# A change to a kernel

A Trainium2 kernel in raw Bass. Each change is traced through the code before it is run; then its result is given, and at the end why.

## The kernel

This version passes the check below. Parts that the changes do not touch are left out, as marked.

~~~python
import math
from contextlib import ExitStack
import concourse.bass as bass
from concourse import mybir
P = 128
F32 = mybir.dt.float32
F32R = mybir.dt.float32r
BF16 = mybir.dt.bfloat16
I32 = mybir.dt.int32
U32 = mybir.dt.uint32
ALU = mybir.AluOpType
ACT = mybir.ActivationFunctionType
AX = mybir.AxisListType
EPS = 1e-5
SLOPE = 0.01
CUTOFF = 5.0
H = 256
HEADS = 4
DH = H // HEADS
R = 64
LOT = 10
GROUP = 4
SPAN = P * GROUP
BLOCK_TILES = 16
BLOCK = P * BLOCK_TILES
class Turns:
    KINDS = {"now": (1, 1), "next": (2, 1), "after": (3, 1),
             "now16": (16, 16), "next16": (32, 16),
             "tiles": (LOT, LOT), "tiles_before": (0, LOT)}
    def __init__(self, eng, name, kinds):
        self.eng, self.kinds = eng, kinds.split()
        self.now, self.next, self.after, self.now16, self.next16, self.tiles, self.tiles_before = (
            eng.alloc_register(f"{name}_{x}") if x in self.kinds else None
            for x in ("now", "next", "after", "now16", "next16", "tiles", "tiles_before"))
# ... lines 35 to 40 left out
                 "tiles": self.tiles, "tiles_before": self.tiles_before}
        return [(every[kind], kind) for kind in self.kinds]
    def tile(self, j):
        return self.eng.snap(self.tiles, min_val=LOT) + (j + 1)
    def tile_before(self, j):
        return self.eng.snap(self.tiles_before, min_val=0) + (j + 1)
    def reach(self, j):
        self.eng.reg_add(self.reached, self.tiles, j + 1)
        return self.reached
    def reach_before(self, j):
        self.eng.reg_add(self.reached, self.tiles_before, j + 1)
        return self.reached
    def step(self):
        for register, kind in self.registers():
            self.eng.reg_add(register, register, self.KINDS[kind][1])
def gnn_kernel(nc, x, src_tiles, dst_tiles, edge_weight_tiles, src_first, dst_first, attr_groups, n_edges,
               weight, attn_l, attn_r, ln_g, ln_b, wqkv_t, bqkv, wo_t, bo, wd_t, bd, out):
    N = x.shape[0]
    BLOCKS = src_tiles.shape[1] // BLOCK_TILES
    TILES = -(-N // (P * LOT)) * LOT
    NP = TILES * P
    assert NP >= N + P, "a window that starts at the last node stays in the tables"
    LOTS = TILES // LOT
    FULL, REST = N // P, N % P
    TAB = H + 2 * HEADS
    MASKED = BLOCKS * BLOCK - n_edges
    xt_tab = nc.dram_tensor("xt_tab", (NP, TAB), F32, kind="Internal").ap()
    q_tab = nc.dram_tensor("q_tab", (NP, 2 * H), F32, kind="Internal").ap()
    kv_tab = nc.dram_tensor("kv_tab", (NP, 2 * H), F32, kind="Internal").ap()
    sum_tab = nc.dram_tensor("sum_tab", (NP, H), F32, kind="Internal").ap()
    with ExitStack() as top:
        def keep(name, shape, dt):
            return top.enter_context(nc.sbuf_tensor(name, shape, dt))
        x_sb = keep("x_sb", [P, TILES, H], F32)
        ident = keep("ident", [P, P], F32)
# ... lines 76 to 80 left out
        wo = keep("wo", [P, 2, H], F32)
        bo_rep = keep("bo_rep", [P, H], F32)
# ... lines 83 to 90 left out
        with nc.cleanup_on_exit(), ExitStack() as ctx:
            def sb(name, shape, dt):
                return ctx.enter_context(nc.sbuf_tensor(name, shape, dt))
            def psum(name, shape, dt):
                return ctx.enter_context(nc.psum_tensor(name, shape, dt))
            def sem(name):
                return nc.alloc_semaphore(name=name)
# ... lines 98 to 114 left out
            spread = sb("spread", [P, BLOCKS], F32)
# ... lines 116 to 122 left out
            turned_ps = psum("turned_ps", [P, 2, 512], F32)
# ... lines 124 to 135 left out
            go = sem("go")
            angle_ready, sine_ready, bd_zero = sem("angle_ready"), sem("sine_ready"), sem("bd_zero")
            landed, stored = ([sem(f"{n}{j}") for j in range(LOT)] for n in ("landed", "stored"))
            turned, turned_copied, projected, projected_copied, out_free = (
                sem(n) for n in ("turned", "turned_copied", "projected", "projected_copied", "out_free"))
            with nc.Block() as block:
                @block.sync
                def _(sp):
                    sp.dma_start(w_ext[:, :, 0:H], weight.rearrange("(k p) n -> p k n", p=P)).then_inc(w_landed, 16)
                    sp.dma_start(attn[:, 0, :], attn_l.rearrange("h d -> (h d)").partition_broadcast(P)).then_inc(w_landed, 16)
                    sp.dma_start(attn[:, 1, :], attn_r.rearrange("h d -> (h d)").partition_broadcast(P)).then_inc(w_landed, 16)
                    sp.wait_ge(zero_ready, 1)
                    turn = Turns(sp, "sp_project", "now16 tiles")
                    sp.sem_inc(out_free, LOT)
                    def release(j):
                        sp.wait_ge(stored[j], turn.now16)
                        sp.sem_inc(out_free, 1)
                    with sp.Fori(0, LOTS) as lot:
                        sp.dma_start(sum_tab[bass.ds(lot * (LOT * P), LOT * P), :].rearrange("(i p) c -> p i c", p=P),
                                     zeros[:].unsqueeze(1).broadcast_to([P, LOT, H])).then_inc(sums_zeroed, 16)
                        for j in range(LOT):
                            reached = turn.reach(j)
                            sp.wait_ge(go, 1)
                            sp.wait_ge(projected_copied, reached)
                            sp.dma_start(xt_tab[bass.ds(lot * (LOT * P) + j * P, P), :], xt_out[:, j, :]).then_inc(stored[j], 16)
                            if j >= 4:
                                release(j - 4)
                        for j in range(LOT - 4, LOT):
                            release(j)
                        turn.step()
                    sp.wait_ge(sums_zeroed, 16 * LOTS)
                @block.gpsimd
                def _(pool):
# ... lines 169 to 185 left out
                    def load(row, j, rows):
                        reached = turn.reach_before(j)
# ... lines 188 to 195 left out
                    for j in range(LOT):
                        first = ((LOTS - 1) * LOT + j) * P
                        if first < N:
                            rows = min(P, N - first)
                            load(slice(first, first + rows), j, rows)
                @block.scalar
                def _(act):
# ... lines 203 to 232 left out
                    nc.scalar.copy(wd_bias[R:P, :], bd_raw[R:P, :]).then_inc(wd_rounded, 1)
                    act.wait_ge(angle_ready, 1)
                    nc.scalar.activation(phase[:], wrapped[:], ACT.Sin, bias=half_pi[:], scale=-math.pi / CUTOFF).then_inc(sine_ready, 1)
# ... lines 236 to 238 left out
                def _(pe):
                    pe.wait_ge(ident_ready, 2)
                    turn = Turns(pe, "pe_project", "now16 tiles tiles_before")
                    pe.sem_inc(turned, LOT)
                    pe.sem_inc(projected, LOT)
                    def turn_tile(j, lands):
                        if lands:
                            pe.wait_ge(landed[j], turn.now16)
                        wait_slot(pe, turned_copied, j, turn)
                        for k in range(2):
                            last = nc.tensor.transpose(turned_ps[:, j % 2, k * P:(k + 1) * P], x_in[:, j, k * P:(k + 1) * P], ident[:])
                        last.then_inc(turned, 1)
                    def lot_products(lands):
                        turn_tile(0, lands[0])
                        for j in range(LOT):
                            if j + 1 < LOT:
                                turn_tile(j + 1, lands[j + 1])
                            pe.wait_ge(turned_copied, turn.tile(j))
# ... lines 257 to 272 left out
                def _(dve):
# ... lines 274 to 282 left out
                    for a in range(2):
                        for k in range(2):
                            last = nc.vector.tensor_tensor(w_attn[:, a, k, :], w_ext[:, k, 0:H], attn[:, a, :], ALU.mult)
                    then(last)
                    for a in range(2):
                        for k in range(2):
                            last = nc.vector.tensor_reduce(w_ext[:, k, H + a * HEADS:H + (a + 1) * HEADS],
                                                           w_attn[:, a, k, :].rearrange("p (h d) -> p h d", h=HEADS), AX.X, ALU.add)
# ... lines 291 to 298 left out
                    nc.vector.tensor_scalar(ends[:, 0, :], ends[:, 0, :], -1.0, None, ALU.mult).then_inc(ends_ready, 1)
# ... lines 300 to 307 left out
                    then(nc.vector.tensor_scalar(turns_i[:], dist[:], 0.5 / CUTOFF, None, ALU.mult))
                    then(nc.vector.tensor_copy(wrapped[:], turns_i[:]))
                    then(nc.vector.scalar_tensor_tensor(out=wrapped[:], in0=wrapped[:], scalar=-2 * CUTOFF, in1=dist[:], op0=ALU.mult, op1=ALU.add))
                    then(nc.vector.scalar_tensor_tensor(out=wrapped[:], in0=wrapped[:], scalar=-1.0, in1=wrapped[:], op0=ALU.mult, op1=ALU.max))
                    then(nc.vector.tensor_scalar(wrapped[:], wrapped[:], -CUTOFF, None, ALU.add))
                    nc.vector.scalar_tensor_tensor(out=wrapped[:], in0=wrapped[:], scalar=-1.0, in1=wrapped[:], op0=ALU.mult, op1=ALU.max).then_inc(angle_ready, 1)
                    dve.wait_ge(bias_done, 2)
                    nc.vector.tensor_tensor(bias_qkv[:, 0:512], bias_ps[0][:], bqkv_rep[:, 0:512], ALU.add)
                    nc.vector.tensor_tensor(bias_qkv[:, 512:768], bias_ps[1][:, 0:256], bqkv_rep[:, 512:768], ALU.add)
                    for k in range(2):
                        nc.vector.tensor_scalar(wqkv[:, k, :], wqkv[:, k, :], ln_cols[:, 0, k:k + 1], None, ALU.mult)
                    dve.wait_ge(all_ready, 1)
                    nc.vector.tensor_scalar(window_f[:], all_ends[:, 0, :], -1.0, None, ALU.mult)
                    then(nc.vector.tensor_tensor(spread[:], all_ends[:, 1, :], all_ends[:, 0, :], ALU.add))
                    nc.vector.tensor_copy(walk[:, 1, :], window_f[:])
                    then(nc.vector.tensor_copy(spread_i[:], spread[:]))
                    then(nc.vector.tensor_single_scalar(spread_i[:], spread_i[:], 7, ALU.arith_shift_right))
                    nc.vector.tensor_scalar(walk[:, 0, :], spread_i[:], 1, None, ALU.add)
                    then(nc.vector.tensor_copy(spread[:], spread_i[:]))
                    then(nc.vector.tensor_reduce(further[:], spread[:], AX.X, ALU.add))
                    nc.vector.tensor_scalar(total[:], further[:], float(BLOCKS), None, ALU.add)
                    dve.wait_ge(iota_ready, 2)
                    nc.vector.tensor_copy(steps[:], steps_i[:])
                    nc.vector.tensor_copy(iota[:], iota_i[:].unsqueeze(2).broadcast_to([P, P, GROUP]))
                    turn = Turns(dve, "dve_project", "tiles tiles_before")
                    dve.sem_inc(projected_copied, LOT)
                    with dve.Fori(0, LOTS):
                        for j in range(LOT):
                            dve.wait_ge(projected, turn.tile(j))
                            dve.wait_ge(out_free, turn.tile_before(j))
                            nc.vector.tensor_copy(xt_out[:, j, :], xt_ps[:, j % 2, 0:TAB]).then_inc(projected_copied, 1)
                        turn.step()
                    dve.wait_ge(wd_rounded, 3)
                    nc.vector.tensor_tensor(wd_hi_lo[R:P, :], wd_raw[R:P, :], wd_hi_lo[R:P, :], ALU.subtract)
                    nc.vector.tensor_tensor(wd_bias[96:97, :], bd_raw[96:97, :], wd_bias[96:97, :], ALU.subtract)
                    dve.wait_ge(sine_ready, 1)
                    then(nc.vector.tensor_scalar(phase[:], phase[:], -0.5, 0.5, ALU.mult, ALU.add))
                    nc.vector.tensor_tensor(cut[:], cut[:], phase[:], ALU.mult)
        layer0(nc, dict(
            x_sb=x_sb, ident=ident, wqkv=wqkv, bias_qkv=bias_qkv, first_idx=first_idx,
            xt_tab=xt_tab, q_tab=q_tab, kv_tab=kv_tab, TILES=TILES, LOTS=LOTS, TAB=TAB))
        edge_stage(nc, dict(
            ident_bf=ident_bf, iota=iota, steps=steps, src_tiles=src_tiles, dst_f=dst_f, cut=cut, window_f=window_f, walk=walk, total=total,
# ... lines 351 to 357 stand in the diff
    else:
        eng.wait_ge(group, turn.tile_before(LOT - 2 + j))
class Scope:
    def __init__(self, nc, ctx, prefix):
        self.nc, self.ctx, self.prefix = nc, ctx, prefix
    def sb(self, name, shape, dt):
        return self.ctx.enter_context(self.nc.sbuf_tensor(self.prefix + name, shape, dt))
    def psum(self, name, shape, dt):
        return self.ctx.enter_context(self.nc.psum_tensor(self.prefix + name, shape, dt))
    def sem(self, name):
        return self.nc.alloc_semaphore(name=self.prefix + name)
    def sems(self, name, n):
        return [self.sem(f"{name}{j}") for j in range(n)]
def layer0(nc, shared):
    x_sb, ident, wqkv, bias_qkv, first_idx = (shared[n] for n in ("x_sb", "ident", "wqkv", "bias_qkv", "first_idx"))
    xt_tab, q_tab, kv_tab, TILES, LOTS, TAB = (shared[n] for n in ("xt_tab", "q_tab", "kv_tab", "TILES", "LOTS", "TAB"))
    with nc.cleanup_on_exit(), ExitStack() as ctx:
        scope = Scope(nc, ctx, "l0_")
        sb, psum, sem, sems = scope.sb, scope.psum, scope.sem, scope.sems
# ... lines 377 to 386 left out
        stats = sb("stats", [P, LOT, 6], F32)
        mean_var = sb("mean_var", [P, LOT, 2], F32)
        inverse = sb("inverse", [P, LOT], F32)
        rstd = sb("rstd", [P, LOT], F32)
        shift = sb("shift", [P, LOT], F32)
        summed = sb("summed", [P, LOT, H], F32)
# ... lines 393 to 397 left out
        turned_ps = psum("turned_ps", [P, 2, 512], F32)
        q_ps = psum("q_ps", [P, 2, 512], F32)
        kv_ps = psum("kv_ps", [P, 2, 2 * H], F32)
        src_landed, dst_landed = sems("src_landed", LOT), sems("dst_landed", LOT)
        idx_ready = sems("idx_ready", 2)
        scored, leaked, topped, centred, exped, totalled, inverted, alpha_ready = (
            sem(n) for n in ("scored", "leaked", "topped", "centred", "exped", "totalled", "inverted", "alpha_ready"))
        weighed_ready, mixed_ready, sum_ready, stat_ready, x1_ready, stat2_ready, normed_ready = (
            sem(n) for n in ("weighed", "mixed", "sum", "stat", "x1", "stat2", "normed_ready"))
        var_ready, inverse_ready, rstd_ready, shift_ready, var2_ready, inverse2_ready, rstd2_ready, shift2_ready = (
            sem(n) for n in ("var_ready", "inverse_ready", "rstd_ready", "shift_ready", "var2_ready", "inverse2_ready", "rstd2_ready", "shift2_ready"))
        padded, padded2 = sem("padded"), sem("padded2")
        turned, turned_copied, q_done, kv_done, q_copied, q_high, q_low, kv_copied, out_free = (
            sem(n) for n in ("turned", "turned_copied", "q_done", "kv_done", "q_copied", "q_high", "q_low", "kv_copied", "out_free"))
        stored, stored2 = sems("stored", LOT), sems("stored2", LOT)
        go = sem("go")
        with nc.Block() as block:
            @block.gpsimd
            def _(pool):
                turn = Turns(pool, "pool_l0", "now next tiles_before")
                pool.sem_inc(go, 1)
                for s in idx_ready:
                    pool.sem_inc(s, 1)
                def copy_indices(end, lot):
                    nc.gpsimd.tensor_copy(idx[:, end, :], first_idx[:, end, bass.ds(lot * LOT, LOT)]).then_inc(idx_ready[end], 1)
                    pool.wait_ge(go, 1)
                    pool.wait_ge(idx_ready[end], turn.next)
                with pool.Fori(0, LOTS) as lot:
                    pool.wait_ge(scored, turn.now)
                    copy_indices(0, lot)
                    for j in range(LOT):
                        pool.indirect_dma_start(by_src[:, j, :], None, xt_tab,
                                                bass.IndirectOffsetOnAxis(ap=idx[:, 0, j:j + 1], axis=0)).then_inc(src_landed[j], 16)
                    pool.wait_ge(weighed_ready, turn.tile_before(LOT - 1))
                    copy_indices(1, lot)
                    for j in range(LOT):
                        reached = turn.reach_before(j)
                        pool.wait_ge(go, 1)
                        pool.wait_ge(weighed_ready, reached)
                        pool.indirect_dma_start(by_dst[:, j, :], None, xt_tab,
                                                bass.IndirectOffsetOnAxis(ap=idx[:, 1, j:j + 1], axis=0)).then_inc(dst_landed[j], 16)
                    turn.step()
            @block.sync
            def _(sp):
                turn = Turns(sp, "sp_l0", "now16 tiles")
                sp.sem_inc(out_free, 2 * LOT)
                def release(j):
                    sp.wait_ge(stored[j], turn.now16)
                    sp.wait_ge(stored2[j], turn.now16)
                    sp.sem_inc(out_free, 1)
                with sp.Fori(0, LOTS) as lot:
                    for j in range(LOT):
                        reached = turn.reach(j)
                        sp.wait_ge(go, 1)
                        sp.wait_ge(q_low, reached)
                        sp.dma_start(q_tab[bass.ds(lot * (LOT * P) + j * P, P), :], q_out[:, j, :].bitcast(F32)).then_inc(stored[j], 16)
                        reached = turn.reach(j)
                        sp.wait_ge(go, 1)
                        sp.wait_ge(kv_copied, reached)
                        sp.dma_start(kv_tab[bass.ds(lot * (LOT * P) + j * P, P), :], kv_out[:, j, :]).then_inc(stored2[j], 16)
                        if j >= 4:
                            release(j - 4)
                    for j in range(LOT - 4, LOT):
                        release(j)
                    turn.step()
            @block.tensor
            def _(pe):
                turn = Turns(pe, "pe_l0", "tiles tiles_before")
                pe.sem_inc(turned, LOT)
                pe.sem_inc(q_done, LOT)
                pe.sem_inc(kv_done, 2 * LOT)
                with pe.Fori(0, LOTS) as lot:
                    def turn_tile(j):
                        pe.wait_ge(normed_ready, turn.tile(j))
                        wait_slot(pe, turned_copied, j, turn)
                        for k in range(2):
                            last = nc.tensor.transpose(turned_ps[:, j % 2, k * P:(k + 1) * P], normed[:, j, k * P:(k + 1) * P], ident[:])
                        last.then_inc(turned, 1)
                    turn_tile(0)
                    for j in range(LOT):
                        if j + 1 < LOT:
                            turn_tile(j + 1)
                        pe.wait_ge(turned_copied, turn.tile(j))
                        wait_slot(pe, q_copied, j, turn)
                        for k in range(2):
                            last = nc.tensor.matmul(q_ps[:, j % 2, 0:H], normed_t[:, j % 2, k * P:(k + 1) * P], wqkv[:, k, 0:H],
                                                    start=(k == 0), stop=(k == 1))
                        last.then_inc(q_done, 1)
                        wait_slot(pe, kv_copied, j, turn)
                        for k in range(2):
                            last = nc.tensor.matmul(kv_ps[:, j % 2, :], normed_t[:, j % 2, k * P:(k + 1) * P], wqkv[:, k, H:3 * H],
                                                    start=(k == 0), stop=(k == 1))
                        last.then_inc(kv_done, 1)
                    turn.step()
            @block.scalar
            def _(act):
# ... lines 494 to 498 left out
                def copy_turned(j):
                    act.wait_ge(turned, turn.tile_before(j))
                    if j >= 2:
                        act.wait_ge(kv_done, turn.tile(j - 2))
                    else:
                        act.wait_ge(kv_done, turn.tile_before(LOT - 2 + j))
                    nc.scalar.copy(normed_t[:, j % 2, :], turned_ps[:, j % 2, 0:H]).then_inc(turned_copied, 1)
# ... lines 506 to 512 left out
                def root(inverses, scales):
                    act.wait_ge(inverses, turn.next)
                    nc.scalar.activation(rstd[:], inverse[:], ACT.Sqrt).then_inc(scales, 1)
                def first_norm(lot):
                    root(inverse_ready, rstd_ready)
                    act.wait_ge(shift_ready, turn.next)
                    for j in range(LOT):
                        nc.scalar.activation(x_sb[:, bass.ds(lot * LOT + j, 1), :].rearrange("p a c -> p (a c)"), summed[:, j, :], ACT.Identity,
                                             bias=shift[:, j:j + 1], scale=rstd[:, j:j + 1]).then_inc(x1_ready, 1)
                def second_norm(lot):
                    root(inverse2_ready, rstd2_ready)
                    act.wait_ge(shift2_ready, turn.next)
                    for j in range(LOT):
                        reached = turn.reach_before(j)
                        act.wait_ge(go, 1)
                        act.wait_ge(turned, reached)
                        nc.scalar.activation(normed[:, j, :],
                                             x_sb[:, bass.ds(lot * LOT + j, 1), :].rearrange("p a c -> p (a c)"), ACT.Identity,
                                             bias=shift[:, j:j + 1], scale=rstd[:, j:j + 1]).then_inc(normed_ready, 1)
# ... lines 532 to 553 left out
            def _(dve):
# ... lines 555 to 596 left out
                def mix(lot, lagged):
                    for i in range(LOT + 4):
# ... lines 599 to 617 left out
                        if 0 <= i - 4 < LOT:
                            j = i - 4
                            reached = turn.reach(j)
# ... lines 621 to 626 left out
                def front(lot, lagged):
# ... lines 628 to 634 left out
                    for i in range(LOT + 1):
                        if i < LOT:
                            reached = turn.reach(i)
# ... lines 638 to 640 left out
                        if i >= 1:
                            reached = turn.reach(i - 1)
# ... lines 643 to 667 left out
        self.cur, self.prev, self.prev2, self.now16, self.next16, self.now32, self.late32 = (
            eng.alloc_register(f"{name}_{x}") if x in self.kinds else None
            for x in ("cur", "prev", "prev2", "now16", "next16", "now32", "late32"))
# ... lines 671 to 683 left out
    def step(self):
        for register, kind in self.registers():
            self.eng.reg_add(register, register, self.KINDS[kind][1])
def edge_stage(nc, shared):
    ident_bf, iota, steps, src_tiles, dst_f, cut, window_f, walk, total, wd_hi_lo, wd_bias = (
        shared[n] for n in ("ident_bf", "iota", "steps", "src_tiles", "dst_f", "cut", "window_f", "walk", "total", "wd_hi_lo", "wd_bias"))
    q_tab, kv_tab, sum_tab, attr_groups, NP, N, BLOCKS = (
        shared[n] for n in ("q_tab", "kv_tab", "sum_tab", "attr_groups", "NP", "N", "BLOCKS"))
    G = GROUP
    GROUPS = BLOCK_TILES // G
    HALF = BLOCK_TILES // 2
    with nc.cleanup_on_exit(), ExitStack() as ctx:
        scope = Scope(nc, ctx, "e_")
        sb, psum, sem, sems = scope.sb, scope.psum, scope.sem, scope.sems
# ... lines 698 to 712 left out
        sums = sb("sums", [P, H], F32)
# ... lines 714 to 720 left out
        stored, prior_landed, all_stored = sem("stored"), sem("prior_landed"), sem("all_stored")
        high_ready, low_ready, hot_ready, turned, hot_t_ready = (
# ... lines 723 to 726 left out
        silu_dot_ready, attn_ready, summed = (sems(n, GROUPS) for n in ("silu_dot_ready", "attn_ready", "summed"))
        place_ready, cut_ready, sums_ready = sem("place_ready"), sem("cut_ready"), sem("sums_ready")
        go, ones_step, pool_ready, dve_ready = sem("go"), sem("ones_step"), sem("pool_ready"), sem("dve_ready")
# ... lines 730 to 743 left out
        with nc.Block() as block:
            @block.sync
            def _(sp):
# ... lines 747 to 750 left out
                def load_attr(c, t):
                    sp.wait_ge(go, 1)
                    sp.wait_ge(low_ready[c], visit.prev)
                    part = attr_groups[bass.ds(t * (GROUPS * R) + c * R, R), :]
# ... lines 755 to 761 left out
                def rows_of(register):
                    row = nc.s_assert_within(sp.snap(register), 0, NP - P,
# ... lines 764 to 799 left out
            def _(pool):
                visit = Visits(pool, "pool_e", "now16")
                pool.sem_inc(go, 1)
                def gather(k):
                    pool.indirect_dma_start(kv[:, k, :], None, kv_tab,
                                            bass.IndirectOffsetOnAxis(ap=idx[:, k:k + 1], axis=0)).then_inc(kv_landed[k // G][k % G // 2], 16)
                def gather_half(half):
                    pool.wait_ge(go, 1)
                    pool.wait_ge(idx_landed[half], visit.now16)
                    for k in range(half * HALF, (half + 1) * HALF):
                        gather(k)
                nc.gpsimd.memset(idx[:], 0).then_inc(ones_step, 1)
                nc.gpsimd.memset(low[:].bitcast(F32), 0.0).then_inc(ones_step, 1)
                pool.wait_ge(ones_step, 2)
                nc.gpsimd.memset(low[64:65, :, :].bitcast(F32), 1.0).then_inc(ones_step, 1)
                pool.wait_ge(ones_step, 3)
                nc.gpsimd.memset(low[96:97, :, :].bitcast(F32), 1.0).then_inc(pool_ready, 1)
                pool.wait_ge(pool_ready, 1)
                for k in range(2 * G, BLOCK_TILES, 2):
                    gather(k)
                with pool.Fori(0, all_visits(pool)):
                    gather_half(0)
                    gather_half(1)
                    visit.step()
            @block.tensor
            def _(pe):
# ... lines 826 to 840 left out
                def gates(c, p):
# ... lines 842 to 845 left out
                    for k in (2 * p, 2 * p + 1):
                        cols = slice(k * P, (k + 1) * P)
# ... lines 848 to 889 left out
            def _(act):
# ... lines 891 to 909 left out
                def weigh(c):
# ... lines 911 to 914 left out
                    else:
                        act.wait_ge(summed[c - 1], visit.prev)
# ... lines 917 to 920 left out
                def copy_hot(c):
                    act.wait_ge(turned[c], visit.cur)
                    act.wait_ge(q_done[slot(c, 2)][1], visit.of(c, 2))
                    nc.scalar.copy(hot_t[:, c % 2, :, :], hot_ps[:, 0:G, :]).then_inc(hot_t_ready[c], 1)
# ... lines 925 to 942 left out
            def _(dve):
# ... lines 944 to 950 left out
                dve.sem_inc(place_ready, 2)
                dve.sem_inc(cut_ready, 2)
                dve.sem_inc(sums_ready, 1)
# ... lines 954 to 960 left out
                def gate_rows(c, p):
# ... lines 962 to 964 left out
                    nc.vector.tensor_tensor(gated[:, pair(s, p), :], kv[:, pair(s, p), :], gate_ps[:, 2 * p:2 * p + 2, :],
                                            ALU.mult).then_inc(gated_ready[s][p], 1)
                def dot_rows(c, p):
# ... lines 968 to 971 left out
                    for k in (2 * p, 2 * p + 1):
                        rows = gated[:, s * G + k, 0:H]
                        last = nc.vector.tensor_tensor_reduce(rows, rows, q_ps[:, k, :], 1.0, 0.0,
                                                              ALU.mult, ALU.add, dot[:, s * G + k:s * G + k + 1])
                    last.then_inc(dotted[s][p], 1)
                def attend(c):
                    s = slot(c, 3)
                    cols = slice(s * G, (s + 1) * G)
# ... lines 980 to 982 left out
                    nc.vector.tensor_tensor(attn[:, cols], silu_dot[:, cols], cut_now[:, cols], ALU.mult).then_inc(attn_ready[s], 1)
# ... lines 984 to 989 left out
                def low_attr(c):
                    dve.wait_ge(high_ready[c], visit.cur)
                    nc.vector.tensor_tensor(low[0:R, c % 2, :], attr[0:R, c, :], high[0:R, c % 2, :], ALU.subtract).then_inc(low_ready[c], 1)
                def take_sums():
                    dve.wait_ge(stored, visit.now16)
                    dve.wait_ge(go, 1)
                    dve.wait_ge(prior_landed, visit.now16)
                    dve.wait_ge(summed[GROUPS - 1], visit.prev)
                    nc.vector.tensor_tensor(sums[:], sum_ps[:, 0:H], prior[:], ALU.add).then_inc(sums_ready, 1)
                dve.wait_ge(dve_ready, 1)
                dve.wait_ge(pool_ready, 1)
                with dve.Fori(0, BLOCKS) as t:
                    n = visits(dve, t)
                    with dve.Fori(0, n) as r:
                        for c in range(GROUPS):
                            gate_rows(c, 0)
                            if c == 0:
                                dve.wait_ge(hot_ready[GROUPS - 1], visit.prev)
                                nc.vector.tensor_scalar(place[:], dst_f[:, bass.ds(t * BLOCK_TILES, BLOCK_TILES)], window_f[:, bass.ds(t, 1)],
                                                        steps[:, bass.ds(r, 1)], ALU.subtract, ALU.subtract).then_inc(place_ready, 1)
                                dot_rows(c, 0)
                                one_hot(c)
                            else:
                                one_hot(c)
                                dot_rows(c, 0)
                            gate_rows(c, 1)
                            attend(c)
                            low_attr(c)
                            if c == GROUPS - 1:
                                take_sums()
                            dot_rows(c, 1)
                            if c == 2:
                                dve.wait_ge(attn_ready[GROUPS - 1], visit.prev)
                                nc.vector.tensor_copy(cut_now[:], cut[:, bass.ds(t * BLOCK_TILES, BLOCK_TILES)]).then_inc(cut_ready, 1)
                        visit.step()
                for c in range(GROUPS - 1):
                    if c < 2:
                        gate_rows(c, 0)
                    attend(c)
                    if c < 2:
                        dot_rows(c, 0)
                        gate_rows(c, 1)
# ... lines 1032 to 1190 stand in the diff
    import concourse.bacc as bacc
    import numpy as np
    from concourse.bass_utils import run_bass_kernel_spmd
    x = np.ascontiguousarray(x)
    n_nodes, n_edges = x.shape[0], len(src)
    blocks = -(-n_edges // BLOCK)
    tiles = -(-n_nodes // (P * LOT)) * LOT
    def by_tile(values):
        values = np.asarray(values)
        whole = values[:(blocks - 1) * BLOCK].reshape(blocks - 1, BLOCK_TILES, P)
        last = values[n_edges - BLOCK:].reshape(1, BLOCK_TILES, P)
        return np.ascontiguousarray(np.concatenate([whole, last]).transpose(2, 0, 1).reshape(P, blocks * BLOCK_TILES))
    def by_group(values):
        values = np.asarray(values)
        whole = values[:(blocks - 1) * BLOCK].reshape(-1, SPAN, R)
        last = values[n_edges - BLOCK:].reshape(-1, SPAN, R)
        return np.ascontiguousarray(np.concatenate([whole, last]).transpose(0, 2, 1).reshape(-1, SPAN))
    def first_edges(values):
        return np.ascontiguousarray(np.asarray(values)[:tiles * P].reshape(tiles, P).T)
    def columns(values):
# ... lines 1211 to 1229 left out
    result = run_bass_kernel_spmd(nc, [{f"{n}_dram": v for n, v in arrays.items()}], core_ids=[0])
    return result.results[0]["out_dram"]
~~~

## The check

Each version is built for the chip and then run in the instruction-level simulator with its race detector on. The run must end, and the outputs must be finite and agree with the reference within bounds. A version can fail by a data race, a semaphore race, a deadlock, NaN or inf, wrong values, a read of memory that it has not written, or a refusal by the build. The simulator fills memory that was never written with NaN and refuses most reads of bytes that still belong to an earlier tile.

## Change 1, to the kernel above

~~~diff
--- before.py
+++ after.py
@@ -351,7 +351,7 @@
             wd_hi_lo=wd_hi_lo, wd_bias=wd_bias, q_tab=q_tab, kv_tab=kv_tab, sum_tab=sum_tab, attr_groups=attr_groups,
             NP=NP, N=N, BLOCKS=BLOCKS))
         output_stage(nc, dict(
-            x_sb=x_sb, ident=ident, wo=wo, bo_rep=bo_rep, sum_tab=sum_tab, out=out, TILES=TILES, LOTS=LOTS, N=N))
+            x_sb=x_sb, ident=ident, wo=wo, bo_rep=bo_rep, sum_tab=sum_tab, out=out, N=N))
 def wait_slot(eng, group, j, turn):
     if j >= 2:
         eng.wait_ge(group, turn.tile(j - 2))
@@ -1032,159 +1032,164 @@
                         dot_rows(c, 1)
                 take_sums()
 def output_stage(nc, shared):
-    x_sb, ident, wo, bo_rep, sum_tab, out, TILES, LOTS, N = (
-        shared[n] for n in ("x_sb", "ident", "wo", "bo_rep", "sum_tab", "out", "TILES", "LOTS", "N"))
+    x_sb, ident, wo, bo_rep, sum_tab, out, N = (
+        shared[n] for n in ("x_sb", "ident", "wo", "bo_rep", "sum_tab", "out", "N"))
+    COUNT = -(-N // P)
+    SLOTS = 3
+    LOW_ROW = 32
+    BIAS_ROWS = 64
+    C = 6
+    def cut_up(sizes):
+        parts, at = [], 0
+        while at < COUNT:
+            size = min(sizes[min(len(parts), len(sizes) - 1)], COUNT - at)
+            parts.append(range(at, at + size))
+            at += size
+        return parts
+    pieces = cut_up((1, 1, 2, 4, 8))
+    whole = (COUNT - 3) // C
+    chunks = cut_up((C,) * whole + (2,))
+    piece_of = {t: i for i, part in enumerate(pieces) for t in part}
     with nc.cleanup_on_exit(), ExitStack() as ctx:
         scope = Scope(nc, ctx, "o_")
         sb, psum, sem, sems = scope.sb, scope.psum, scope.sem, scope.sems
-        sums = sb("sums", [P, LOT, H], F32)
-        sums_t = sb("sums_t", [P, 2, 2 * P], F32)
-        summed = sb("summed", [P, LOT, H], F32)
-        stats = sb("stats", [P, LOT, 6], F32)
-        mean_var = sb("mean_var", [P, LOT, 2], F32)
-        padded_var = sb("padded_var", [P, LOT], F32)
-        inverse = sb("inverse", [P, LOT], F32)
-        rstd = sb("rstd", [P, LOT], F32)
-        shift = sb("shift", [P, LOT], F32)
-        result = sb("result", [P, LOT, H], F32)
+        sums = sb("sums", [P, COUNT, H], F32)
+        sums_t = sb("sums_t", [P, SLOTS, 2 * P], F32)
+        stats = sb("stats", [P, COUNT, 6], F32)
+        mean_var = sb("mean_var", [P, COUNT, 2], F32)
+        padded_var = sb("padded_var", [P, COUNT], F32)
+        inverse = sb("inverse", [P, COUNT], F32)
+        rstd = sb("rstd", [P, COUNT], F32)
+        shift = sb("shift", [P, COUNT], F32)
+        bias_rows = sb("bias_rows", [BIAS_ROWS, H], F32R)
+        ones_rows = sb("ones_rows", [BIAS_ROWS, P], F32R)
         turned_ps = psum("turned_ps", [P, 2, 512], F32)
-        out_ps = psum("out_ps", [P, 2, 512], F32)
-        landed, stored, go = sems("landed", LOT), sems("stored", LOT), sem("go")
-        turned, turned_copied, done, biased, sum_ready, stat_ready, result_ready, result_free = (
-            sem(n) for n in ("turned", "turned_copied", "done", "biased", "sum_ready", "stat_ready", "result_ready", "result_free"))
+        out_ps = psum("out_ps", [P, SLOTS, 512], F32)
+        landed, stored = sems("landed", len(pieces)), sem("stored")
+        rows_zero, rows_high, rows_ready = sem("rows_zero"), sem("rows_high"), sem("rows_ready")
+        turned, turned_copied, done, sum_ready, stat_ready, result_ready = (
+            sem(n) for n in ("turned", "turned_copied", "done", "sum_ready", "stat_ready", "result_ready"))
         var_ready, padded, inverse_ready, rstd_ready, shift_ready = (
             sem(n) for n in ("var_ready", "padded", "inverse_ready", "rstd_ready", "shift_ready"))
+        def span(part):
+            return slice(part[0], part[-1] + 1)
         with nc.Block() as block:
             @block.sync
             def _(sp):
-                turn = Turns(sp, "sp_o", "tiles_before")
-                with sp.Fori(0, LOTS) as lot:
-                    for j in range(LOT):
-                        reached = turn.reach_before(j)
-                        sp.wait_ge(go, 1)
-                        sp.wait_ge(turned, reached)
-                        sp.dma_start(sums[:, j, :], sum_tab[bass.ds(lot * (LOT * P) + j * P, P), :]).then_inc(landed[j], 16)
-                    turn.step()
-            @block.gpsimd
-            def _(pool):
-                turn = Turns(pool, "pool_o", "now16 tiles")
-                pool.sem_inc(go, 1)
-                pool.sem_inc(result_free, 2 * LOT)
-                def store(row, j, rows):
-                    reached = turn.reach(j)
-                    pool.wait_ge(go, 1)
-                    pool.wait_ge(result_ready, reached)
-                    pool.dma_start(out[row, :], result[0:rows, j, :]).then_inc(stored[j], 16)
-                def release(j):
-                    pool.wait_ge(stored[j], turn.now16)
-                    pool.sem_inc(result_free, 1)
-                with pool.Fori(0, LOTS - 1) as lot:
-                    for j in range(LOT):
-                        store(bass.ds(lot * (LOT * P) + j * P, P), j, P)
-                        if j >= 3:
-                            release(j - 3)
-                    for j in range(LOT - 3, LOT):
-                        release(j)
-                    turn.step()
-                for j in range(LOT):
-                    first = ((LOTS - 1) * LOT + j) * P
-                    if first < N:
-                        rows = min(P, N - first)
-                        store(slice(first, first + rows), j, rows)
-                for j in range(LOT):
-                    if ((LOTS - 1) * LOT + j) * P < N:
-                        pool.wait_ge(stored[j], 16 * LOTS)
+                for i, part in enumerate(pieces):
+                    sp.dma_start(sums[:, span(part), :],
+                                 sum_tab[part[0] * P:(part[-1] + 1) * P, :].rearrange("(i p) c -> p i c", p=P)).then_inc(landed[i], 16)
+                for t in range(COUNT):
+                    rows = min(P, N - t * P)
+                    sp.wait_ge(result_ready, t + 1)
+                    sp.dma_start(out[t * P:t * P + rows, :], sums[0:rows, t, :]).then_inc(stored, 16)
+                sp.wait_ge(stored, 16 * COUNT)
             @block.tensor
             def _(pe):
-                turn = Turns(pe, "pe_o", "now16 tiles tiles_before")
-                pe.sem_inc(turned, LOT)
-                pe.sem_inc(done, LOT)
-                def turn_tile(j):
-                    pe.wait_ge(landed[j], turn.now16)
-                    wait_slot(pe, turned_copied, j, turn)
+                def turn_tile(t):
+                    if t in (part[0] for part in pieces):
+                        pe.wait_ge(landed[piece_of[t]], 16)
+                    if t >= 2:
+                        pe.wait_ge(turned_copied, t - 1)
                     for k in range(2):
-                        last = nc.tensor.transpose(turned_ps[:, j % 2, k * P:(k + 1) * P], sums[:, j, k * P:(k + 1) * P], ident[:])
+                        last = nc.tensor.transpose(turned_ps[:, t % 2, k * P:(k + 1) * P], sums[:, t, k * P:(k + 1) * P], ident[:])
                     last.then_inc(turned, 1)
-                with pe.Fori(0, LOTS):
-                    turn_tile(0)
-                    for j in range(LOT):
-                        if j + 1 < LOT:
-                            turn_tile(j + 1)
-                        pe.wait_ge(turned_copied, turn.tile(j))
-                        wait_slot(pe, biased, j, turn)
-                        for k in range(2):
-                            last = nc.tensor.matmul(out_ps[:, j % 2, 0:H], sums_t[:, j % 2, k * P:(k + 1) * P], wo[:, k, :],
-                                                    start=(k == 0), stop=(k == 1))
-                        last.then_inc(done, 1)
-                    turn.step()
+                turn_tile(0)
+                turn_tile(1)
+                pe.wait_ge(rows_ready, 1)
+                for t in range(COUNT):
+                    if t + 2 < COUNT:
+                        turn_tile(t + 2)
+                    pe.wait_ge(turned_copied, t + 1)
+                    if t >= SLOTS:
+                        pe.wait_ge(sum_ready, t - SLOTS + 1)
+                    nc.tensor.matmul(out_ps[:, t % SLOTS, 0:H], ones_rows[:], bias_rows[:], start=True, stop=False)
+                    for k in range(2):
+                        last = nc.tensor.matmul(out_ps[:, t % SLOTS, 0:H], sums_t[:, t % SLOTS, k * P:(k + 1) * P], wo[:, k, :],
+                                                start=False, stop=(k == 1))
+                    last.then_inc(done, 1)
             @block.scalar
             def _(act):
-                turn = Turns(act, "act_o", "now next tiles tiles_before")
-                act.sem_inc(turned_copied, LOT)
-                act.sem_inc(result_ready, LOT)
-                act.sem_inc(rstd_ready, 1)
-                nc.scalar.preload_act_table(ACT.Sqrt)
-                def copy_turned(j):
-                    act.wait_ge(turned, turn.tile(j))
-                    wait_slot(act, done, j, turn)
-                    nc.scalar.copy(sums_t[:, j % 2, :], turned_ps[:, j % 2, 0:H]).then_inc(turned_copied, 1)
-                def root():
-                    act.wait_ge(inverse_ready, turn.next)
-                    nc.scalar.activation(rstd[:], inverse[:], ACT.Sqrt).then_inc(rstd_ready, 1)
-                def norm(j):
-                    act.wait_ge(shift_ready, turn.now)
-                    act.wait_ge(result_free, turn.tile_before(j))
-                    nc.scalar.activation(result[:, j, :], summed[:, j, :], ACT.Identity, bias=shift[:, j:j + 1],
-                                         scale=rstd[:, j:j + 1]).then_inc(result_ready, 1)
-                for j in range(LOT):
-                    copy_turned(j)
-                root()
-                turn.step()
-                with act.Fori(1, LOTS):
-                    for j in range(LOT):
-                        copy_turned(j)
-                        norm(j)
-                    root()
-                    turn.step()
-                for j in range(LOT):
-                    norm(j)
+                def copy_turned(t):
+                    act.wait_ge(turned, t + 1)
+                    if t >= SLOTS:
+                        act.wait_ge(done, t - SLOTS + 1)
+                    nc.scalar.copy(sums_t[:, t % SLOTS, :], turned_ps[:, t % 2, 0:H]).then_inc(turned_copied, 1)
+                def root(g):
+                    act.wait_ge(inverse_ready, g + 1)
+                    nc.scalar.activation(rstd[:, span(chunks[g])], inverse[:, span(chunks[g])], ACT.Sqrt).then_inc(rstd_ready, 1)
+                def norm(g, t):
+                    if t == chunks[g][0]:
+                        act.wait_ge(shift_ready, g + 1)
+                    nc.scalar.activation(sums[:, t, :], x_sb[:, t, :], ACT.Identity, bias=shift[:, t:t + 1],
+                                         scale=rstd[:, t:t + 1]).then_inc(result_ready, 1)
+                act.wait_ge(rows_zero, 1)
+                for row in (0, LOW_ROW):
+                    last = nc.scalar.copy(bias_rows[row:row + 1, :], bo_rep[row:row + 1, :])
+                last.then_inc(rows_high, 1)
+                for g in range(len(chunks) + 1):
+                    copies = list(chunks[g]) if g < len(chunks) else []
+                    norms = list(chunks[g - 1]) if g else []
+                    for t in copies[:3]:
+                        copy_turned(t)
+                    if g:
+                        root(g - 1)
+                    rest = copies[3:]
+                    while norms or rest:
+                        for t in norms[:2]:
+                            norm(g - 1, t)
+                        for t in rest[:1]:
+                            copy_turned(t)
+                        norms, rest = norms[2:], rest[1:]
             @block.vector
             def _(dve):
-                turn = Turns(dve, "dve_o", "next tiles tiles_before")
-                for s in (biased, sum_ready, stat_ready):
-                    dve.sem_inc(s, LOT)
-                for s in (var_ready, padded, inverse_ready, shift_ready):
-                    dve.sem_inc(s, 1)
-                with dve.Fori(0, LOTS) as lot:
-                    for i in range(LOT + 3):
-                        if i < LOT:
-                            dve.wait_ge(done, turn.tile(i))
-                            dve.wait_ge(result_ready, turn.tile_before(i))
-                            nc.vector.tensor_tensor(summed[:, i, :], out_ps[:, i % 2, 0:H], bo_rep[:], ALU.add).then_inc(biased, 1)
-                        if 0 <= i - 1 < LOT:
-                            j = i - 1
-                            dve.wait_ge(biased, turn.tile(j))
-                            nc.vector.scalar_tensor_tensor(out=summed[:, j, :], in0=x_sb[:, bass.ds(lot * LOT + j, 1), :].rearrange("p a c -> p (a c)"),
-                                                           scalar=2.0, in1=summed[:, j, :], op0=ALU.mult, op1=ALU.add).then_inc(sum_ready, 1)
-                        if 0 <= i - 2 < LOT:
-                            j = i - 2
-                            dve.wait_ge(sum_ready, turn.tile(j))
-                            nc.vector.bn_stats(stats[:, j, :], summed[:, j, :]).then_inc(stat_ready, 1)
-                        if 0 <= i - 3 < LOT:
-                            j = i - 3
-                            reached = turn.reach(j)
-                            dve.wait_ge(go, 1)
-                            dve.wait_ge(stat_ready, reached)
-                            last = nc.vector.bn_aggr(mean_var[:, j, :], stats[:, j, :])
-                    last.then_inc(var_ready, 1)
-                    dve.wait_ge(var_ready, turn.next)
-                    nc.vector.tensor_scalar(padded_var[:], mean_var[:, :, 1], EPS, None, ALU.add).then_inc(padded, 1)
-                    dve.wait_ge(padded, turn.next)
-                    nc.vector.reciprocal(inverse[:], padded_var[:]).then_inc(inverse_ready, 1)
-                    dve.wait_ge(rstd_ready, turn.next)
-                    nc.vector.scalar_tensor_tensor(out=shift[:], in0=mean_var[:, :, 0], scalar=-1.0, in1=rstd[:],
+                def add_rest(t):
+                    dve.wait_ge(done, t + 1)
+                    nc.vector.scalar_tensor_tensor(out=x_sb[:, t, :], in0=x_sb[:, t, :], scalar=2.0, in1=out_ps[:, t % SLOTS, 0:H],
+                                                   op0=ALU.mult, op1=ALU.add).then_inc(sum_ready, 1)
+                def spread(t):
+                    dve.wait_ge(sum_ready, t + 1)
+                    nc.vector.bn_stats(stats[:, t, :], x_sb[:, t, :]).then_inc(stat_ready, 1)
+                def gather_stats(g, t):
+                    dve.wait_ge(stat_ready, t + 1)
+                    last = nc.vector.bn_aggr(mean_var[:, t, :], stats[:, t, :])
+                    if t == chunks[g][-1]:
+                        last.then_inc(var_ready, 1)
+                def invert(g):
+                    cols = span(chunks[g])
+                    dve.wait_ge(var_ready, g + 1)
+                    nc.vector.tensor_scalar(padded_var[:, cols], mean_var[:, cols, 1], EPS, None, ALU.add).then_inc(padded, 1)
+                    dve.wait_ge(padded, g + 1)
+                    nc.vector.reciprocal(inverse[:, cols], padded_var[:, cols]).then_inc(inverse_ready, 1)
+                def shifts(g):
+                    cols = span(chunks[g])
+                    dve.wait_ge(rstd_ready, g + 1)
+                    nc.vector.scalar_tensor_tensor(out=shift[:, cols], in0=mean_var[:, cols, 0], scalar=-1.0, in1=rstd[:, cols],
                                                    op0=ALU.mult, op1=ALU.mult).then_inc(shift_ready, 1)
-                    turn.step()
+                nc.vector.memset(bias_rows[:].bitcast(F32), 0.0)
+                nc.vector.memset(ones_rows[:].bitcast(F32), 0.0).then_inc(rows_zero, 1)
+                dve.wait_ge(rows_zero, 1)
+                for row in (0, LOW_ROW):
+                    nc.vector.memset(ones_rows[row:row + 1, :].bitcast(F32), 1.0)
+                dve.wait_ge(rows_high, 1)
+                nc.vector.tensor_tensor(bias_rows[LOW_ROW:LOW_ROW + 1, :], bo_rep[LOW_ROW:LOW_ROW + 1, :], bias_rows[LOW_ROW:LOW_ROW + 1, :],
+                                        ALU.subtract).then_inc(rows_ready, 1)
+                for g, part in enumerate(chunks):
+                    add_rest(part[0])
+                    if g:
+                        gather_stats(g - 1, chunks[g - 1][-1])
+                        invert(g - 1)
+                    spread(part[0])
+                    for t in part[1:]:
+                        add_rest(t)
+                        if t == part[1] and g:
+                            shifts(g - 1)
+                        gather_stats(g, t - 1)
+                        spread(t)
+                last = len(chunks) - 1
+                gather_stats(last, chunks[last][-1])
+                invert(last)
+                shifts(last)
 def kernel(x, src, dst, edge_attr_64, edge_weight, L0_gnn_weight, L0_gnn_attn_l, L0_gnn_attn_r, L1_gnn_ln_g, L1_gnn_ln_b,
            L1_gnn_Wq, L1_gnn_bq, L1_gnn_Wk, L1_gnn_bk, L1_gnn_Wv, L1_gnn_bv, L1_gnn_Wo, L1_gnn_bo,
            L1_gnn_Wdk, L1_gnn_bdk, L1_gnn_Wdv, L1_gnn_bdv):
~~~

### Trace

1. The diff, in order.
 - Call site: `TILES` and `LOTS` leave the dict passed to `output_stage`.
 - Header: `COUNT`, `SLOTS = 3`, `C = 6`, `cut_up`, `pieces` and `chunks` are new compile-time partitions of the tiles.
 - Buffers: `sums` and the statistics gain `COUNT` slots. `sums_t` gets 3 slots and `out_ps` 3 banks. `summed` and `result` go. `bias_rows` and `ones_rows` (F32R, 64 partitions) arrive.
 - Semaphores: `landed` per piece, one `stored`, and three `rows_*`. `go`, `biased` and `result_free` go.
 - Sync: loads by piece, and now also the stores. The gpsimd block is removed.
 - Tensor: unrolled, with a bias product opening each group.
 - Scalar: bias rounding, copies, `root` per chunk, and `norm` from `x_sb` into `sums`.
 - Vector: the sum is formed in place in `x_sb`, with statistics per chunk.

2. Loads and stores. A piece reads `sum_tab[part[0] * P:(part[-1] + 1) * P, :]`, at most COUNT*P rows. NP is a multiple of P no smaller than N, so this stays in bounds. The `sums_zeroed` loop wrote every row of `sum_tab`. `landed[i]` has a single 16-step DMA each, and PE waits for it at the first tile of each piece. Is a store able to meet a load on `sums[:, t, :]`? The store waits `result_ready >= t + 1`; `norm` sits behind `shift_ready`, which sits behind `done`, which sits behind the transposes and `landed`. The order is complete. `stored` is tested only at its full total, 16*COUNT, so partial counts from different DMAs cannot satisfy it early. With the gpsimd block gone, no remaining wait needs `go` or `result_free`.

3. Bias rows. DVE zeroes both tiles, increments `rows_zero`, and waits on it before writing ones into rows 0 and 32. ACT waits on the same semaphore, copies `bo_rep` into rows 0 and 32, and increments `rows_high`. DVE then subtracts in row 32, leaving the low part there, and increments `rows_ready`. PE waits for that before its first product. Every one of the 64 rows is written: 62 are zero, two carry the high and low parts. Both SBUF inputs of the subtraction start at partition 32, one quadrant. The two matmul operands are both F32R, [64,128] and [64,256], and the output is 256 columns, within one bank. `bo_rep` crosses from an earlier stage; its load and wait are in left-out lines, so nothing is claimed about them.

4. PSUM and slots. PSUM holds 2 banks of `turned_ps` plus 3 of `out_ps`, 5 of 8. Transposing tile 2 into bank 0 waits `turned_copied >= 1`, so tile 0's copy is out. Tile 3's products into out slot 0 wait `sum_ready >= 1`, so DVE has read tile 0. ACT's copy of tile 3 into `sums_t` slot 0 waits `done >= 1`. A middle tile 20 needs copied 19, sum 18 and done 18 respectively; these match t-1, t-2 and t-2. The PSUM page of the Trainium skill says a first matmul with `first_mm` clears bits over the bank it writes. Here `start=True` is on the bias product alone, each group has its own bank, and the following two products add. DVE takes one PSUM input. These accesses hold.

5. In-place `x_sb`. `add_rest` writes tile t; `bn_stats` waits `sum_ready >= t + 1`; `norm` reads it after `shift_ready`. `bn_aggr` waits `stat_ready >= t + 1`, and `var_ready` follows the chunk's last one. `rstd` written by ACT is read back by ACT only after `shift_ready`, which DVE raises after `rstd_ready`. Column ranges of chunks are disjoint.

6. First chunk boundary. Chunk 0 is tiles 0–5, chunk 1 is 6–11. ACT in its g=1 trip copies 6, 7, 8 and then calls `root(0)`. DVE does `add_rest(6)`, `gather_stats(0, 5)`, `invert(0)`, `spread(6)`, `add_rest(7)`, `shifts(0)`. Does PE reach `done` = 8 before ACT's root? Product 7 needs `turned_copied >= 8`, supplied by the copy of tile 7, and `sum_ready >= 5`, already there. The copy of 8 needs `turned >= 9`, from `turn_tile(8)` at PE's t=6, which needs copied 7. The cycle does not close; `rstd_ready` reaches 1, `shift_ready` reaches 1, and the norms run.

7. Last chunks. `shifts(g - 1)` is issued only by `if t == part[1] and g:` inside `for t in part[1:]`. Can a chunk have one tile? `whole = (COUNT - 3) // C` leaves 3 to 8 tiles, cut in twos. Because 6*whole is even, that remainder has COUNT's parity: an odd COUNT gives a final chunk of one tile. Then `part[1:]` is empty and `shifts(last - 1)` is never issued.

8. The odd case with numbers. Take COUNT = 79: whole = 12, 72 tiles in sixes, then 2, 2, 2, 1, making 16 chunks with last = 15. DVE at g=15 does `add_rest(78)`, gathers and inverts chunk 14, `spread(78)`, and leaves the loop with `shift_ready` at 14 (chunks 0–13). It then gathers and inverts chunk 15, and `shifts(15)` waits `rstd_ready >= 16`. ACT at g=15 copies tile 78, runs `root(14)` making `rstd_ready` 15, and `norm(14, 76)` waits `shift_ready >= 15`. `root(15)` comes only in the g=16 trip, after those norms. DVE waits for ACT's root and ACT waits for DVE's shift. Sync also stays at `result_ready >= 77`. Nothing else increments either semaphore.

9. Which parity does the check use? N is not in the printed lines. The assertion `NP >= N + P` needs nearly a spare tile at the end, which excludes sizes such as 5000 (NP 5120). LOT = 10 pads least when COUNT is just under a multiple of ten; N = 10000 gives COUNT 79, TILES 80 and NP 10240, which satisfies it. That is an inference, not a printed fact; with an even COUNT the last chunk has two tiles and step 6's order carries to the end.

10. Weighing. Slots, banks, bias rows, DMA counts and in-place writes all close. The one fault is the missing `shifts` call before a one-tile last chunk. It is certain on every schedule when COUNT is odd and absent when even. Sizes that suit LOT = 10 and the assertion lean to an odd COUNT, so the forecast is a hang between the scalar and vector engines near the end of `output_stage`.

Verdict before the run: it deadlocks (chance of passing: 39 in 100).

### Result

The version deadlocked.

~~~text
DeadlockException: Deadlock detected!
simulate(): machine quiescent with 10 timeline(s) still parked — deadlock:
  Core 0: DVE waits for ACT, ACT waits for DVE.
  The program has branches, so an instruction said to be still to come may never run.
  Core 0: DVE is stuck at I-5832 (TensorScalarPtr, kernel.py:1167): o_rstd_ready (Sem123) is 10 and must be >= 11. ACT I-5463 (Activation, kernel.py:1120) would add 1, but comes 2 instructions after I-5460, where ACT is stuck.
  Core 0: ACT is stuck at I-5460 (Activation, kernel.py:1124): o_shift_ready (Sem124) is 9 and must be >= 10. DVE I-5832 (TensorScalarPtr, kernel.py:1167) would add 1, but DVE is stuck at it.
  Core 0: PE is stuck at I-5840 (EventSemaphore, just after kernel.py:1108): barrier_Pool_Activation_PE_DVE_SP_release (Sem97) is 0 and must be >= 1. PL I-5847 (EventSemaphore, just before kernel.py:1053) would add 4, but comes 1 instruction after I-5846, where PL is stuck; 1 more instruction would add to it.
  Core 0: PL is stuck at I-5846 (EventSemaphore, just before kernel.py:1053): barrier_Pool_Activation_PE_DVE_SP_gather (Sem96) i
~~~

## Trying a fix

Step 7, with step 8's cycle, found it. DVE waits in `shifts(10)` for `o_rstd_ready` 11, holding 10; ACT waits in `norm` for `o_shift_ready` 10, holding 9: eleven chunks, the last of one tile, skipped `shifts(9)`. The repair issues it after the empty inner loop.

~~~diff
--- before.py
+++ after.py
@@ -1187,4 +1187,6 @@
                         gather_stats(g, t - 1)
                         spread(t)
+                    if g and len(part) == 1:
+                        shifts(g - 1)
                 last = len(chunks) - 1
                 gather_stats(last, chunks[last][-1])
~~~

For the one-tile chunk, `shifts(9)` waits for `root(9)`, which follows ACT's copy of that tile and needs only `invert(9)`, already issued. It raises `o_shift_ready` to 10, ACT's norms run, and `root(10)` then answers `shifts(10)`. Longer chunks keep their single call, and no buffer is added. The remaining risk is in what the hang hid: the final stores and the comparison of values, including the split bias rows. Chance of passing: 91 in 100.

The patched version passed the check.

The run confirms the cure under the check, at the N used there, not on a chip: the single hunk supplies both the increment and the `shift` columns of chunk 9. The final stores and the values, which the hang had hidden, also hold. It gives up nothing of the change and adds no wait for longer chunks. No other printed call depends on a chunk's second tile, so nothing else needs mending. An even COUNT was not run.

## Why change 1 failed

The rule comes from the code: two engines hang when each waits for an increment that the other issues only past its own wait, and no other instruction adds to either semaphore. Before the change, each trip over a lot of LOT tiles computed `shift` once, unconditionally, after its tile loop. The Trainium skill's page on debugging hangs lists unsatisfiable semaphore waits as a cause of hangs, so a chip would hang too.

The trace in hindsight. Step 7 decided it, and step 8 followed it to the right pair of waits. Recounted: 79 tiles give 12 sixes, then 2, 2, 2, 1, so 16 chunks, with `shift_ready` at 14, `rstd_ready` at 15 and sync at `result_ready >= 77`.

Step 9's parity rested on a guess, since N is not printed, and the run settles it as odd. COUNT 79 was only an example: eleven chunks with a single-tile last one fit COUNT 49, 53 or 57. Step 9 also says that `NP >= N + P` needs nearly a spare tile; it needs a whole one, P rows, which leaves its two examples as they were. Step 3 left the load of `bo_rep` to lines left out; the patched version, which passes with the same bias lines, supports it in the simulator. No second fault was named, and none showed.

To carry over. When a call for the previous chunk hangs on the second element of the current chunk, compute the shortest chunk the partition can produce and check that every increment is still issued when it has one element.
